# A change to a kernel

A Trainium2 kernel in raw Bass. Each change is traced through the code before it is run; then its result is given, and at the end why.

## The inputs

The reference program's inputs, by name, type and shape:

~~~text
x: float32 [6250, 256]
src: int32 [100000]
dst: int32 [100000]
edge_attr_64: float32 [100000, 64]
edge_type_6: int32 [100000]
edge_weight: float32 [100000]
node_type_3: int32 [6250]
L0_gnn_ln_g: float32 [256]
L0_gnn_ln_b: float32 [256]
L0_gnn_Wq: float32 [256, 256]
L0_gnn_bq: float32 [256]
L0_gnn_Wk: float32 [256, 256]
L0_gnn_bk: float32 [256]
L0_gnn_Wv: float32 [256, 256]
L0_gnn_bv: float32 [256]
L0_gnn_Wo: float32 [256, 256]
L0_gnn_bo: float32 [256]
L0_gnn_Wdk: float32 [256, 64]
L0_gnn_bdk: float32 [256]
L0_gnn_Wdv: float32 [256, 64]
L0_gnn_bdv: float32 [256]
L1_gnn_Wk: float32 [3, 256, 256]
L1_gnn_bk: float32 [3, 256]
L1_gnn_Wq: float32 [3, 256, 256]
L1_gnn_bq: float32 [3, 256]
L1_gnn_Wv: float32 [3, 256, 256]
L1_gnn_bv: float32 [3, 256]
L1_gnn_Wa: float32 [3, 256, 256]
L1_gnn_ba: float32 [3, 256]
L1_gnn_rel_pri: float32 [6, 4]
L1_gnn_rel_att: float32 [6, 4, 64, 64]
L1_gnn_rel_msg: float32 [6, 4, 64, 64]
L1_gnn_skip: float32 [3]
L1_gnn_ln_g: float32 [3, 256]
L1_gnn_ln_b: float32 [3, 256]
~~~

## The kernel

This version passes the check below. Parts that the changes do not touch are left out, as marked.

~~~python
from contextlib import ExitStack
import numpy as np
import concourse.bass as bass
from concourse import mybir
F32 = mybir.dt.float32
F32R = mybir.dt.float32r
BF16 = mybir.dt.bfloat16
I32 = mybir.dt.int32
ALU = mybir.AluOpType
ACT = mybir.ActivationFunctionType
AX = mybir.AxisListType.X
ds = bass.ds
P = 128
N, E, D, R = 6250, 100000, 256, 64
TYPES, RELS, HEADS = 3, 6, 4
DK = D // HEADS
HALF = D // P
EPS = 1e-5
CUTOFF = 5.0
SUB = 21
SEG = SUB * RELS
PER_GROUP = 6
# ... lines 23 to 27 left out
MINIS = E // MINI
# ... lines 29 to 31 left out
T0, T1 = 4, 3
CH0, CH1 = T0 * P, T1 * P
U = 8
BIG = 2.0 ** 100
FLOOR = -1e25
MIN_STEPS = 3
PARTS = 3
Q_ROW = PARTS * D + 2
SUB_ROWS, SUB_COLS = 100, 3
assert SUB_ROWS * SUB_COLS == SUBS and REAL_PARTS * PER_PART == E
class Item:
    def __init__(self, i, off, unroll):
        self.i, self.off, self.unroll = i, off, unroll
    def slot(self, depth):
        return self.off % depth
    def prev(self, n=1):
        return Item(self.i, self.off - n, self.unroll)
# ... lines 49 to 57 left out
def wait(eng, sem, item, lag=0, per=1, extra=0):
    value = item.count(lag, per, extra)
    if not (isinstance(value, int) and value <= 0):
        eng.wait_ge(sem, value)
# ... lines 62 to 85 left out
def run_chunks(eng, steps, stages):
    most = max(lag for lag, _ in stages)
    for s in range(2 * U):
        for lag, f in stages:
            if s >= lag:
                f(Item(s // U, s % U - lag, U))
    with eng.Fori(2, steps) as i:
        for u in range(U):
            for lag, f in stages:
                f(Item(i, u - lag, U))
    for e in range(most):
        for lag, f in stages:
            if e < lag:
                f(Item(steps, e - lag, U))
def halves(ap):
    return ap.rearrange("(c p) n -> p c n", p=P)
def build(nc, x, rec, edge_feat_t, node_type, w0, out):
    with ExitStack() as top:
        def sem(name):
            return nc.alloc_semaphore(name=name)
        def sems(name, n):
            return [sem(f"{name}{k}") for k in range(n)]
        def keep(name, shape, dt=F32):
            return top.enter_context(nc.sbuf_tensor(name, shape, dt))
# ... lines 110 to 122 left out
        ident = keep("ident", [P, P])
        iota = keep("iota", [P, GROUP])
        eps, one, minus_big = keep("eps", [P, 1]), keep("one", [P, 1]), keep("minus_big", [P, 1])
# ... lines 126 to 129 left out
        before = nc.snapshot_sems()
# ... lines 131 to 142 left out
def prepare(nc, c):
    sem = c["sem"]
    w0 = c["w0"]
    with ExitStack() as ctx:
        def sb(name, shape, dt=F32):
            return ctx.enter_context(nc.sbuf_tensor(name, shape, dt))
# ... lines 149 to 159 left out
        junk = sb("junk", [SUB_ROWS, MINIS])
# ... lines 161 to 173 left out
        with nc.Block() as block:
# ... lines 175 to 197 left out
            def _(act):
                act.wait_ge(clipped, 1)
                act.wait_ge(filled, 1)
                act.activation(cosine[:], clip[:], ACT.Sin, bias=half_pi[:],
                               scale=-float(np.pi) / CUTOFF).then_inc(cosine_ready, 1)
# ... lines 203 to 268 left out
def nodes_0(nc, c):
    sem, sems = c["sem"], c["sems"]
    w0 = c["w0"]
    UN = 4
    with ExitStack() as ctx:
        def sb(name, shape, dt=F32):
            return ctx.enter_context(nc.sbuf_tensor(name, shape, dt))
        def ps(name, shape):
            return ctx.enter_context(nc.psum_tensor(name, shape, F32))
# ... lines 278 to 311 left out
        held = sem("node0_held")
        with nc.Block() as block:
# ... lines 314 to 358 left out
            def _(act):
                act.wait_ge(w_loaded, 80)
                def root(a):
                    def f(it):
                        k = it.slot(4)
                        wait(act, mean_ready[a], it)
                        wait(act, shift_ready[a], it, 4)
                        act.activation(std[a][k][:], mv[a][k][:, 1:2], ACT.Sqrt,
                                       bias=c["eps"][0:GROUP, :]).then_inc(std_ready[a], 1)
                    return f
                def relu(it):
# ... lines 370 to 373 left out
                    act.activation(hs[k][:], xs[k][:], ACT.Relu, bias=shift[0][k][:],
                                   scale=rstd[0][k][:]).then_inc(h_ready, 1)
                def norm(it):
# ... lines 377 to 379 left out
                    act.activation(xn[k][:], hs[k][:], ACT.Identity, bias=shift[1][k][:],
                                   scale=rstd[1][k][:]).then_inc(xn_ready, 1)
                def affine(it):
# ... lines 383 to 385 left out
                    for j in range(HALF):
                        act.activation(xnT[k][:, j, :], xnT_p[k % 2][:, j, :], ACT.Identity, bias=beta_t[:, j:j + 1],
                                       scale=gamma_t[:, j:j + 1]).then_inc(xnT_ready, 1)
# ... lines 389 to 412 left out
                    def f(it):
                        k = it.slot(4)
                        if a == 0:
                            wait_slot(dve, x_loaded, it)
                        else:
                            wait(dve, h_ready, it)
                        dve.bn_stats(stat[a][k][:], src[k][:]).then_inc(stat_ready[a], 1)
                    return f
                def moments(a):
                    def f(it):
                        k = it.slot(4)
                        wait(dve, stat_ready[a], it)
                        dve.sem_inc(held, 1)
                        wait(dve, shift_ready[a], it, 4)
                        dve.sem_inc(held, 1)
                        dve.bn_aggr(mv[a][k][:], stat[a][k][:]).then_inc(mean_ready[a], 1)
                    return f
                def inverse(a):
                    def f(it):
                        k = it.slot(4)
                        wait(dve, std_ready[a], it)
                        wait(dve, h_ready if a == 0 else xn_ready, it, 4)
                        dve.reciprocal(rstd[a][k][:], std[a][k][:]).then_inc(rstd_ready[a], 1)
                    return f
                def offset(a):
                    def f(it):
                        k = it.slot(4)
                        wait(dve, rstd_ready[a], it)
                        dve.scalar_tensor_tensor(shift[a][k][:], mv[a][k][:, 0:1], -1.0, rstd[a][k][:],
                                                 ALU.mult, ALU.mult).then_inc(shift_ready[a], 1)
# ... lines 443 to 484 left out
def edges_0(nc, c):
    sem, sems = c["sem"], c["sems"]
    w0 = c["w0"]
    with ExitStack() as ctx:
        def sb(name, shape, dt=F32):
            return ctx.enter_context(nc.sbuf_tensor(name, shape, dt))
        def ps(name, shape):
            return ctx.enter_context(nc.psum_tensor(name, shape, F32))
# ... lines 493 to 506 left out
        hot = [sb(f"hot{k}", [P, T0, GROUP]) for k in range(4)]
        hotT = [sb(f"hotT{k}", [GROUP, T0, P], BF16) for k in range(2)]
# ... lines 509 to 516 left out
        qe_p = ps("qe_p", [P, T0, D])
        hotT_p = ps("hotT_p", [GROUP, T0, P])
        sum_p = ps("sum_p", [GROUP, 2, D])
# ... lines 520 to 523 left out
        local_ready, hot_ready = sem("local_ready"), sem("hot_ready")
        hotT_turned, hotT_ready = sem("hotT_turned"), sem("hotT_ready")
# ... lines 526 to 529 left out
        stored, held = sem("total_stored"), sem("edge0_held")
# ... lines 531 to 533 left out
        with nc.Block() as block:
            @block.sync
            def _(sp):
# ... lines 537 to 540 left out
                steps = chunk_steps(sp, c["steps0"])
# ... lines 542 to 575 left out
                def store(it):
# ... lines 577 to 580 left out
                    wait(sp, stored, it, 1, per=16)
                    sp.sem_inc(held, 1)
                    sp.dma_start(c["agg_d"][ds(b * GROUP, GROUP), :], total[k][:]).then_inc(stored, 16)
                run_chunks(sp, steps, ((0, load), (5, store)))
                sp.wait_ge(stored, Item(steps, -1, U).count(per=16))
                sp.sem_inc(held, 1)
                sp.wait_ge(c["w1_loaded"], 16 * len(c["w1"]))
            @block.gpsimd
            def _(pool):
                steps = chunk_steps(pool, c["steps0"])
                def gather(it):
                    k = it.slot(U)
                    wait_slot(pool, loaded, it, LOADS)
                    pool.sem_inc(held, 1)
                    wait(pool, msg_ready, it, U)
                    pool.sem_inc(held, 1)
# ... lines 597 to 601 left out
                def split_rest(it):
                    k, s = it.slot(2), it.slot(U)
                    wait(pool, lead_ready, it, per=2)
                    pool.sem_inc(held, 1)
                    wait(pool, gates_summed, it, 2, per=T0)
                    pool.sem_inc(held, 1)
# ... lines 608 to 611 left out
            def _(act):
                steps = chunk_steps(act, c["steps0"])
                def split_lead(it):
                    k, s = it.slot(2), it.slot(U)
                    wait_slot(act, loaded, it, LOADS)
                    wait(act, gates_summed, it, 2, per=T0)
                    act.copy(parts[k][0:R, :], feat[s][:]).then_inc(lead_ready, 1)
                    act.copy(lead[k][0:R, :], feat[s][:]).then_inc(lead_ready, 1)
                def hot_out(it):
                    k = it.slot(2)
                    wait(act, hotT_turned, it)
                    wait(act, qe_ready, it, 2)
                    act.copy(hotT[k][:], hotT_p[:]).then_inc(hotT_ready, 1)
# ... lines 625 to 637 left out
            def _(dve):
# ... lines 639 to 654 left out
                steps = chunk_steps(dve, c["steps0"])
                def locate(it):
# ... lines 657 to 661 left out
                    wait(dve, hot_ready, it, 2)
                    dve.tensor_scalar(local[k][:], rec[s][:, :, 1], first_of(s), None,
                                      ALU.subtract).then_inc(local_ready, 1)
                def one_hot(it):
                    wait(dve, local_ready, it)
                    wait(dve, msg_summed, it, 4)
                    dve.tensor_tensor(hot[it.slot(4)][:],
                                      c["iota"][:].rearrange("p (o n) -> p o n", o=1).to_broadcast([P, T0, GROUP]),
                                      local[it.slot(2)][:].rearrange("p (t o) -> p t o", o=1).to_broadcast(
                                          [P, T0, GROUP]), ALU.is_equal).then_inc(hot_ready, 1)
                def q_times_k(it):
# ... lines 673 to 675 left out
                    dve.tensor_tensor(qk[k][:], qe_p[:], kv[s][:, :, 0:D], ALU.mult).then_inc(qk_ready, 1)
                def scores(it):
                    k = it.slot(2)
                    wait(dve, gates_ready, it, per=T0)
                    dve.sem_inc(held, 1)
                    wait(dve, qk_ready, it)
                    dve.sem_inc(held, 1)
# ... lines 683 to 686 left out
                def add_total(it):
                    k, s = it.slot(2), it.slot(U)
                    wait(dve, msg_summed, it)
                    wait(dve, stored, it, U, per=16)
                    wait(dve, total_ready, it, 1)
                    dve.scalar_tensor_tensor(total[s][:], total[it.prev().slot(U)][:], keep[s][:],
                                             sum_p[:, k, :], ALU.mult, ALU.add).then_inc(total_ready, 1)
                def weights(it):
# ... lines 695 to 708 left out
            def _(pe):
                pe.wait_ge(w_ready, 1)
                steps = chunk_steps(pe, c["steps0"])
                def turn(it):
                    wait(pe, hot_ready, it)
                    wait(pe, hotT_ready, it, 1)
                    for t in range(T0):
                        ins = pe.transpose(hotT_p[:, t, :], hot[it.slot(4)][:, t, :], c["ident"][:])
                    ins.then_inc(hotT_turned, 1)
# ... lines 718 to 726 left out
                def q_of_edges(it):
                    k, s = it.slot(2), it.slot(U)
                    wait(pe, hotT_ready, it)
# ... lines 730 to 744 left out
def nodes_1(nc, c):
    sem, sems = c["sem"], c["sems"]
    w0 = c["w0"]
    UN = 4
    KINDS = TYPES * HALF
    with ExitStack() as ctx:
        def sb(name, shape, dt=F32):
            return ctx.enter_context(nc.sbuf_tensor(name, shape, dt))
        def ps(name, shape):
            return ctx.enter_context(nc.psum_tensor(name, shape, F32))
# ... lines 755 to 761 left out
        bias = [sb(f"b_kvq{k}", [GROUP, 3 * D]) for k in range(4)]
# ... lines 763 to 800 left out
        held = sem("node1_held")
        LOADS = 4
        with nc.Block() as block:
            @block.sync
            def _(sp):
                def load(it):
# ... lines 807 to 809 left out
                    sp.sem_inc(held, 1)
                    wait(sp, kinds_ready, it, 4)
                    sp.sem_inc(held, 1)
# ... lines 813 to 842 left out
            def _(pool):
                def gather(it):
                    k = it.slot(4)
                    wait_slot(pool, loaded, it, LOADS)
                    pool.sem_inc(held, 1)
                    wait(pool, q_ready, it, 4)
                    pool.sem_inc(held, 1)
# ... lines 850 to 859 left out
            def _(act):
                act.copy(w_lead[:], w_raw[:]).then_inc(w_lead_ready, 1)
                act.wait_ge(scaled, RELS * HALF)
                act.copy(a_lead[:], a_raw[:]).then_inc(w_lead_ready, 1)
                def agg_out(it):
# ... lines 865 to 867 left out
                    act.copy(aggT[k][:], aggT_p).then_inc(aggT_ready, 1)
                def root(it):
# ... lines 870 to 872 left out
                    act.activation(std[k][:], mv[k][:, 1:2], ACT.Sqrt, bias=c["eps"][0:GROUP, :]).then_inc(std_ready, 1)
                def relu(it):
# ... lines 875 to 879 left out
                    act.activation(h1[k][:], x1[k][:], ACT.Relu, bias=shift[k][:], scale=rstd[k][:]).then_inc(h1_ready, 1)
                def h_lead(it):
# ... lines 882 to 884 left out
                    act.copy(hT_lead[k][:], hT[k][:]).then_inc(hT_lead_ready, 1)
                def q_lead(it):
# ... lines 887 to 889 left out
                    act.copy(qT_lead[k][:], qT_p).then_inc(qT_lead_ready, 1)
                def rel_first_part(it):
# ... lines 892 to 895 left out
                    for pair in range(PAIRS):
                        act.copy(qrel[k][:, 2 * pair:2 * pair + 2, 0, :], rel_p[pair][:]).then_inc(rel_first, 1)
                def rel_second_part(it):
                    k = it.slot(2)
                    wait(act, rel_left, it)
                    act.copy(qrel[k][:, :, 1, :], qrel_rest[k][:]).then_inc(rel_second, 1)
# ... lines 902 to 904 left out
            def _(dve):
# ... lines 906 to 921 left out
                def residual(it):
# ... lines 923 to 926 left out
                    dve.tensor_tensor(x1[k][:], agg_p[0:GROUP, 1, :], xh[k][:], ALU.add).then_inc(x1_ready, 1)
# ... lines 928 to 930 left out
                    dve.sem_inc(held, 1)
                    wait(dve, shift_ready, it, 4)
                    dve.sem_inc(held, 1)
                    dve.bn_aggr(mv[k][:], stat[k][:]).then_inc(mean_ready, 1)
                def scale(it):
# ... lines 936 to 956 left out
                def kvq_out(it):
# ... lines 958 to 962 left out
                    dve.tensor_tensor(kv[k][:], kv_p[:], bias[k][:, 0:2 * D], ALU.add).then_inc(kv_ready, 1)
                    wait(dve, q_summed, it)
                    wait(dve, qT_turned, it, 2)
                    dve.tensor_tensor(q[it.slot(2)][:], q_p[0:GROUP, 0, :], bias[k][:, 2 * D:3 * D],
                                      ALU.add).then_inc(q_ready, 1)
# ... lines 968 to 984 left out
            def _(pe):
# ... lines 986 to 1006 left out
                def project(it):
# ... lines 1008 to 1019 left out
                    sum_parts(kv_p[:], slice(0, 2 * D)).then_inc(kv_summed, 1)
                    wait(pe, qT_split, it, 1)
                    sum_parts(q_p[0:GROUP, 0, :], slice(2 * D, 3 * D)).then_inc(q_summed, 1)
                def turn_q(it):
                    wait(pe, q_ready, it)
                    for j in range(HALF):
                        ins = pe.transpose(qT_p[:, j, :], q[it.slot(2)][:, j * P:(j + 1) * P],
                                           c["ident"][0:GROUP, 0:GROUP])
                    ins.then_inc(qT_turned, 1)
                def relate(it):
# ... lines 1030 to 1032 left out
                    for pair in range(PAIRS):
                        rels = slice(2 * pair, 2 * pair + 2)
# ... lines 1035 to 1041 left out
                                        (7, relate)), UN)
def edges_1(nc, c):
    sem, sems = c["sem"], c["sems"]
    w0 = c["w0"]
    Q1_ROW = PARTS * D
    with ExitStack() as ctx:
        def sb(name, shape, dt=F32):
            return ctx.enter_context(nc.sbuf_tensor(name, shape, dt))
        def ps(name, shape, dt=F32):
# ... lines 1051 to 1069 stand in the diff
        peak_rest = [sb(f"peak_rest{k}", [SEG, HEADS]) for k in range(2)]
# ... lines 1071 to 1095 stand in the diff
        LOADS = 3
        with nc.Block() as block:
# ... lines 1098 to 1104 stand in the diff
                used = [sp.alloc_register(f"used1{k}") for k in range(U)]
                sp.reg_mov(blk, 0)
                sp.reg_mov(k_in, 0)
                def load(it):
                    k = it.slot(U)
                    b = sp.snap(blk, min_val=0, max_val=SUBS)
                    sp.reg_load((first, n), c["runs1"][0:1, ds(b, 1), :])
                    sp.reg_mul(at, k_in, CH1 // MINI)
                    sp.reg_add(at, at, first)
                    sp.reg_mul(at, at, MINI)
                    edge = sp.snap(at, min_val=0, max_val=EP - CH1)
# ... lines 1116 to 1119 left out
                    wait(sp, acc_ready, it, U)
                    sp.sem_inc(held, 1)
                    sp.dma_start(rec[k][:], c["rec_d"][ds(edge, CH1), :].rearrange("(p t) f -> p t f", t=T1)
                                 ).then_inc(loaded[k], 16)
                    sp.dma_start(qrel[k][:], c["qrel_d"][ds(sub * SEG, SEG), :]).then_inc(loaded[k], 16)
                    sp.dma_start(par[k][:], w0["par1"][ds(flag * P, P), ds(sub * 2, 2)]).then_inc(loaded[k], 16)
# ... lines 1126 to 1132 left out
                def store(it):
                    k = it.slot(U)
                    b = sp.snap(used[k], min_val=0, max_val=SUBS)
                    wait(sp, acc_ready, it)
                    sp.sem_inc(held, 1)
                    wait(sp, stored, it, 1, per=16)
                    sp.sem_inc(held, 1)
# ... lines 1140 to 1142 left out
                sp.wait_ge(stored, Item(steps, -1, U).count(per=16))
                sp.sem_inc(held, 1)
            @block.gpsimd
            def _(pool):
                pool.wait_ge(filled, U + 1)
                steps = chunk_steps(pool, c["steps1"])
                def gather(ts):
                    def f(it):
                        k = it.slot(U)
                        if ts[0] == 0:
                            wait_slot(pool, loaded, it, LOADS)
                            pool.sem_inc(held, 1)
                            wait(pool, wv_ready, it, U)
                            pool.sem_inc(held, 1)
                        for t in ts:
                            pool.indirect_dma_start(
                                kv[k][:, t, :], None, c["kv1_d"],
                                bass.IndirectOffsetOnAxis(ap=rec[k][:, t, 0:1].bitcast(I32), axis=0)
                            ).then_inc(gathered[k], 16)
                    return f
                def lead_part(j):
                    def f(it):
                        k = it.slot(2)
                        if j == 0:
                            hold(pool, held, score_ready, it.count())
                            wait(pool, partsT_turned, it, 2)
                            pool.sem_inc(held, 1)
                        else:
                            hold(pool, held, split_ready, it.count(1, 4, 2 * j))
                        src = score[it.slot(4)] if j == 0 else rest[k][j - 1]
                        pool.tensor_copy(parts[k][:, :, j, :], src[:]).then_inc(split_ready, 1)
                    return f
                def rest_part(j):
                    def f(it):
                        k = it.slot(2)
                        pool.wait_ge(split_ready, it.count(1, 4, 2 * j + 1))
                        src = score[it.slot(4)] if j == 0 else rest[k][j - 1]
                        if j == 0:
                            pool.tensor_tensor(rest[k][0][:], src[:], parts[k][:, :, j, :],
                                               ALU.subtract).then_inc(split_ready, 1)
                        else:
                            pool.tensor_tensor(parts[k][:, :, j + 1, :], src[:], parts[k][:, :, j, :],
                                               ALU.subtract).then_inc(split_ready, 1)
                    return f
                def fade_acc(it):
                    s, last = it.slot(U), it.prev().slot(U)
                    hold(pool, held, fade_ready, it.count())
                    wait(pool, acc_ready, it, 1)
                    pool.sem_inc(held, 1)
                    pool.tensor_tensor(faded[it.slot(2)][:], acc[last][:], fade[s][:].rearrange(
                        "s (h o) -> s h o", o=1).to_broadcast([SEG, HEADS, DK + 1]), ALU.mult).then_inc(faded_ready, 1)
                run_chunks(pool, steps, ((0, gather((0,))), (2, lead_part(0)), (2, rest_part(0)), (2, lead_part(1)),
                                         (2, rest_part(1)), (0, gather((1,))), (5, fade_acc), (0, gather((2,)))))
# ... lines 1196 to 1211 stand in the diff
                    wait(act, summed, it, 2)
                    act.activation(wv[k][:, :, :, DK], diff[k][:], ACT.Exp).then_inc(weight_ready, 1)
                    wait(act, drop_ready, it)
                    wait(act, faded_ready, it, U)
                    act.activation(fade[s][:], drop[s][:], ACT.Exp).then_inc(fade_ready, 1)
                def values(t):
                    def f(it):
                        k, s = it.slot(2), it.slot(U)
                        if t == 0:
                            wait(act, weight_ready, it)
                            wait_slot(act, gathered, it, T1)
                        for h in range(HEADS):
                            ins = act.activation(wv[k][:, t, h, 0:DK], kv[s][:, t, D + h * DK:D + (h + 1) * DK],
                                                 ACT.Copy, scale=wv[k][:, t, h, DK:DK + 1])
                        if t == T1 - 1:
                            ins.then_inc(wv_ready, 1)
                    return f
# ... lines 1229 to 1236 stand in the diff
                for k in range(U):
                    dve.memset(peak[k][:], 0.0)
                    dve.memset(acc[k][:], 0.0).then_inc(filled, 1)
                dve.tensor_copy(identity[:], c["ident"][:]).then_inc(filled, 1)
                dve.wait_ge(filled, U + 1)
                steps = chunk_steps(dve, c["steps1"])
                def one_hot(it):
                    s = it.slot(U)
                    wait_slot(dve, loaded, it, LOADS)
                    wait(dve, summed, it, U)
                    dve.scalar_tensor_tensor(
                        hot[s][:], c["iota"][:].rearrange("p (o n) -> p o n", o=1).to_broadcast([P, T1, SEG]),
                        par[s][:, 0:1], rec[s][:, :, 2:3].to_broadcast([P, T1, SEG]),
                        ALU.add, ALU.is_equal).then_inc(hot_ready, 1)
                def q_times_k(it):
                    k, s = it.slot(2), it.slot(U)
                    wait(dve, qe_ready, it)
                    wait_slot(dve, gathered, it, T1)
                    wait(dve, score_ready, it, 2)
                    dve.tensor_tensor(qk[k][:].rearrange("p t h e -> p t (h e)"), qe_p[:, 0:T1, :], kv[s][:, :, 0:D],
                                      ALU.mult).then_inc(qk_ready, 1)
                def scores(it):
# ... lines 1259 to 1272 stand in the diff
                    wait(dve, peak_ready, it, 1)
                    dve.tensor_tensor(old[s][:], peak[it.prev().slot(U)][:],
                                      par[s][0:SEG, 1:2].to_broadcast([SEG, HEADS]), ALU.add).then_inc(old_ready, 1)
# ... lines 1276 to 1282 stand in the diff
                def peak_drop(it):
                    s = it.slot(U)
                    wait(dve, peak_ready, it)
                    wait(dve, fade_ready, it, U)
                    dve.tensor_tensor(drop[s][:], old[s][:], peak[s][:], ALU.subtract).then_inc(drop_ready, 1)
                def peak_part(j):
                    def f(it):
# ... lines 1290 to 1296 stand in the diff
                            dve.wait_ge(peak_split, it.count(1, 4, 1))
                            dve.tensor_tensor(peak_rest[k][:], peak[s][:], peak_parts[k][:, 0, :],
                                              ALU.subtract).then_inc(peak_split, 1)
                        elif j == 2:
                            dve.wait_ge(peak_split, it.count(1, 4, 2))
                            dve.tensor_scalar(peak_parts[k][:, 1, :], peak_rest[k][:], 1.0, None,
                                              ALU.mult).then_inc(peak_split, 1)
                        else:
                            dve.wait_ge(peak_split, it.count(1, 4, 3))
# ... lines 1306 to 1335 stand in the diff
                    wait(pe, qk_ready, it, 1)
                    for t in range(T1):
                        for j in range(PARTS):
                            ins = pe.matmul(qe_p[:, t, :], hotT[k][:, t * P:(t + 1) * P],
                                            qrel[s][:, j * D:(j + 1) * D], start=j == 0, stop=j == PARTS - 1)
                    ins.then_inc(qe_ready, 1)
                def turn_parts(it):
                    k = it.slot(2)
                    wait(pe, split_ready, it, per=4)
                    wait(pe, partsT_ready, it, 1)
                    for t in range(T1):
                        ins = pe.transpose(partsT_p[:, t * P:(t + 1) * P],
                                           parts[k][:, t].rearrange("p j h -> p (j h)"), identity[:])
# ... lines 1349 to 1385 stand in the diff
    w0 = c["w0"]
    UN = 8
    with ExitStack() as ctx:
        def sb(name, shape, dt=F32):
            return ctx.enter_context(nc.sbuf_tensor(name, shape, dt))
        def ps(name, shape):
            return ctx.enter_context(nc.psum_tensor(name, shape, F32))
        m_rel = sb("m_rel", [P, RELS, HALF, P])
# ... lines 1394 to 1398 left out
        acc = [sb(f"acc_in{k}", [SEG, PER_GROUP, HEADS, DK + 1]) for k in range(2)]
# ... lines 1400 to 1407 left out
        mass = [sb(f"mass_o{k}", [SEG, PER_GROUP, HEADS]) for k in range(2)]
# ... lines 1409 to 1435 left out
        spread_ready, count_summed, count_ready = sem("spread_o"), sem("count_summed"), sem("count_ready")
# ... lines 1437 to 1444 left out
        stored, held = sems("out_stored", UN), sem("out_held")
# ... lines 1446 to 1454 left out
        with nc.Block() as block:
            @block.sync
            def _(sp):
# ... lines 1458 to 1460 left out
                def load(it):
# ... lines 1462 to 1464 left out
                    sp.sem_inc(held, 1)
                    wait(sp, mean_pool, it, 2)
                    sp.sem_inc(held, 1)
# ... lines 1468 to 1485 left out
            def _(pool):
                def gather(it):
                    k = it.slot(UN)
                    wait_slot(pool, loaded, it, LOADS)
                    pool.sem_inc(held, 1)
                    wait(pool, affine_ready, it, UN)
                    pool.sem_inc(held, 1)
# ... lines 1493 to 1496 left out
                    pool.tensor_tensor(xh[k][:], x1[k][:], h1[k][:], ALU.add).then_inc(xh_ready, 1)
# ... lines 1498 to 1505 left out
                def means(it):
                    k = it.slot(2)
                    wait(pool, inv_ready, it)
                    wait(pool, meanT_turned, it, 2, per=PAIRS)
                    weigh(pool, k, slice(DVE_SUBS, PER_GROUP)).then_inc(mean_pool, 1)
                def affine(it):
# ... lines 1512 to 1515 left out
                    pool.tensor_tensor(normed[k][:], normed[k][:], beta_less[k][:], ALU.add).then_inc(affine_ready, 1)
                run_stages(pool, GROUPS, ((5, affine), (0, gather), (0, means), (2, less_h)), UN)
            @block.scalar
            def _(act):
# ... lines 1520 to 1530 left out
                def root(it):
# ... lines 1532 to 1534 left out
                    act.activation(std[k][:], mv[k][:, 1:2], ACT.Sqrt, bias=c["eps"][0:GROUP, :]).then_inc(std_ready, 1)
                def norm(it):
# ... lines 1537 to 1539 left out
                    act.activation(normed[k][:], mixed[k][:], ACT.Identity, bias=shift[k][:],
                                   scale=rstd[k][:]).then_inc(normed_ready, 1)
                run_stages(act, GROUPS, ((1, turn_out), (4, norm), (3, root)), UN)
            @block.vector
            def _(dve):
# ... lines 1545 to 1547 left out
                def kinds(it):
# ... lines 1549 to 1556 left out
                    dve.sem_inc(held, 1)
                    dve.tensor_tensor_reduce(row_kind[k][:], row_kind[k][:], gain[0:GROUP, :], 1.0, 0.0, ALU.mult,
                                             ALU.add, alpha[k][:]).then_inc(alpha_ready, 1)
                def inverses(it):
# ... lines 1561 to 1563 left out
                    dve.tensor_scalar(mass[k][:], acc[k][:, :, :, DK], 0.5, None, ALU.max).then_inc(mass_ready, 1)
                    wait(dve, count_summed, it, 2)
                    dve.tensor_scalar(here[k][:], acc[k][:, :, 0, DK], 0.5, None, ALU.is_gt).then_inc(here_ready, 1)
                def means(it):
# ... lines 1568 to 1572 left out
                    dve.tensor_tensor(spread[k][:], same_node[:].rearrange("s (o n) -> s o n", o=1).to_broadcast(
                        [SEG, PER_GROUP, SUB]), here[k][:].rearrange("s (j o) -> s j o", o=1).to_broadcast(
                        [SEG, PER_GROUP, SUB]), ALU.mult).then_inc(spread_ready, 1)
                    wait(dve, inv_ready, it)
                    wait(dve, meanT_turned, it, 2, per=PAIRS)
                    weigh(dve, k, slice(0, DVE_SUBS)).then_inc(mean_ready, 1)
# ... lines 1579 to 1605 left out
                def transform(it):
# ... lines 1607 to 1610 left out
                    dve.scalar_tensor_tensor(trans[k][:], trans_p[:], per_rel[k][:], ba_less[k][:],
                                             ALU.mult, ALU.add).then_inc(trans_ready, 1)
                def mix(it):
# ... lines 1614 to 1616 left out
                    dve.scalar_tensor_tensor(mixed[k][:], trans[k][:], alpha[k][:], h1[k][:],
                                             ALU.mult, ALU.add).then_inc(mixed_ready, 1)
# ... lines 1619 to 1622 left out
                def variance(it):
                    k = it.slot(UN)
                    wait(dve, stat_ready, it)
                    dve.sem_inc(held, 1)
                    wait(dve, shift_ready, it, UN)
                    dve.sem_inc(held, 1)
                    dve.bn_aggr(mv[k][:], stat[k][:]).then_inc(var_ready, 1)
                def scale(it):
# ... lines 1631 to 1639 left out
                def finish(it):
# ... lines 1641 to 1645 left out
                    dve.scalar_tensor_tensor(res[k][:], normed[k][:], count[k][:, 1:2], xh[k][:],
                                             ALU.mult, ALU.add).then_inc(res_ready, 1)
# ... lines 1648 to 1651 left out
            def _(pe):
                pe.wait_ge(w_loaded, 16 * WEIGHTS)
                pe.wait_ge(filled, 1)
                def turn(it):
                    k = it.slot(2)
                    wait(pe, spread_ready, it)
# ... lines 1658 to 1662 left out
                    for pair in range(PAIRS):
                        if pair == 0:
                            wait(pe, meanT_act, it, 1, per=2)
# ... lines 1666 to 1675 left out
                def relate(it):
                    k = it.slot(2)
                    wait(pe, meanT_act, it, per=2)
# ... lines 1679 to 1695 left out
def device_arrays(a):
    def f(name):
        return np.ascontiguousarray(a[name])
# ... lines 1699 to 1718 left out
    spread_head = np.zeros((PARTS, HEADS, HEADS, SEG), np.float32)
    for h in range(HEADS):
        spread_head[:, h, h, :] = 1.0
    return {
        "x": padded(f("x"), NP),
        "rec": rec,
        "edge_feat_t": np.ascontiguousarray(padded(f("edge_attr_64"), EP).T),
        "node_type": padded(f("node_type_3").astype(np.int32, copy=False), NP)[None, :],
        "w_qkv": np.concatenate([f("L0_gnn_Wq").T, f("L0_gnn_Wk").T, f("L0_gnn_Wv").T], 1),
        "b_qkv": np.concatenate([f("L0_gnn_bq"), f("L0_gnn_bk"), f("L0_gnn_bv")])[None, :],
        "b_o": f("L0_gnn_bo")[None, :],
        "gamma_t": np.ascontiguousarray(f("L0_gnn_ln_g").reshape(HALF, P).T),
        "beta_t": np.ascontiguousarray(f("L0_gnn_ln_b").reshape(HALF, P).T),
        "w_edge": np.concatenate([f("L0_gnn_Wdk").T, f("L0_gnn_Wdv").T], 1),
        "b_edge": np.concatenate([f("L0_gnn_bdk"), f("L0_gnn_bdv")])[None, :],
        "ident": np.eye(P, dtype=np.float32),
        "iota": np.arange(GROUP, dtype=np.float32)[None, :],
        "begin": np.ascontiguousarray((SUB * np.arange(SUBS, dtype=np.float32)).reshape(SUB_COLS, SUB_ROWS).T),
        "w_o": f("L0_gnn_Wo").T,
        "w_kvq1": np.concatenate([f("L1_gnn_Wk"), f("L1_gnn_Wv"), f("L1_gnn_Wq")], 2).reshape(TYPES * D, 3 * D),
        "b_kvq1": np.concatenate([f("L1_gnn_bk"), f("L1_gnn_bv"), f("L1_gnn_bq")], 1),
        "a_rel": a_rel,
        "m_rel": m_rel,
        "prior": prior,
        "par1": par1.reshape(2 * P, 2 * SUBS),
        "spread_head": spread_head.reshape(PARTS * HEADS, HEADS, SEG).astype(mybir.dt.np(BF16)),
# ... lines 1745 to 1751 stand in the diff
    import concourse.bacc as bacc
    from concourse.bass_utils import run_bass_kernel_spmd
    nc = bacc.Bacc("TRN2", target_bir_lowering=False, num_devices=1)
    arrays, aps = {}, {}
    for name, v in device_arrays(inputs).items():
        v = np.ascontiguousarray(v)
        arrays["in_" + name] = v
        aps[name] = nc.dram_tensor("in_" + name, v.shape, mybir.dt.from_np(v.dtype), kind="ExternalInput").ap()
# ... lines 1760 to 1763 left out
~~~

## The check

Each version is built for the chip and then run in the instruction-level simulator with its race detector on. The run must end, and the outputs must be finite and agree with the reference within bounds. A version can fail by a data race, a semaphore race, a deadlock, NaN or inf, wrong values, a read of memory that it has not written, or a refusal by the build. The simulator fills memory that was never written with NaN and refuses most reads of bytes that still belong to an earlier tile.

## Change 1, to the kernel above

~~~diff
--- before.py
+++ after.py
@@ -1051,19 +1051,19 @@
             return ctx.enter_context(nc.psum_tensor(name, shape, dt))
         spread_head = sb("spread_head", [HEADS * PARTS, HEADS, SEG], BF16)
         identity = sb("ident_bf16", [P, P], BF16)
-        mask_diag = sb("mask_diag", [P, P], BF16)
         rec = [sb(f"rec1{k}", [P, T1, 4]) for k in range(U)]
         qrel = [sb(f"qrel1{k}", [SEG, Q1_ROW], BF16) for k in range(U)]
         par = [sb(f"par1{k}", [P, 2]) for k in range(U)]
         kv = [sb(f"kv1c{k}", [P, T1, 2 * D]) for k in range(U)]
         hot = [sb(f"hot1{k}", [P, T1, SEG]) for k in range(U)]
-        cold = [sb(f"cold1{k}", [P, T1, SEG], BF16) for k in range(4)]
+        mask = [sb(f"mask{k}", [SEG, CH1]) for k in range(4)]
         hotT = [sb(f"hotT1{k}", [SEG, CH1], BF16) for k in range(4)]
         qk = [sb(f"qk1{k}", [P, T1, HEADS, DK]) for k in range(2)]
         score = [sb(f"score{k}", [P, T1, HEADS]) for k in range(4)]
         rest = [[sb(f"score_rest{k}{j}", [P, T1, HEADS]) for j in range(PARTS - 1)] for k in range(2)]
         parts = [sb(f"score_parts{k}", [P, T1, PARTS, HEADS], BF16) for k in range(2)]
         partsT = [sb(f"score_partsT{k}", [PARTS * HEADS, CH1], BF16) for k in range(2)]
+        junk = [sb(f"masked_scores{k}", [SEG, HEADS, CH1]) for k in range(2)]
         top = [sb(f"top{k}", [SEG, HEADS]) for k in range(U)]
         old = [sb(f"old{k}", [SEG, HEADS]) for k in range(U)]
         peak = [sb(f"peak{k}", [SEG, HEADS]) for k in range(U)]
@@ -1071,25 +1071,32 @@
         peak_parts = [sb(f"peak_parts{k}", [SEG, PARTS, HEADS], BF16) for k in range(2)]
         drop = [sb(f"drop{k}", [SEG, HEADS]) for k in range(U)]
         fade = [sb(f"fade{k}", [SEG, HEADS]) for k in range(U)]
+        of_edge = [sb(f"of_edge{k}", [P, T1, HEADS]) for k in range(2)]
         diff = [sb(f"diff{k}", [P, T1, HEADS]) for k in range(2)]
         wv = [sb(f"wv{k}", [P, T1, HEADS, DK + 1]) for k in range(2)]
         faded = [sb(f"faded{k}", [SEG, HEADS, DK + 1]) for k in range(2)]
         acc = [sb(f"acc{k}", [SEG, HEADS, DK + 1]) for k in range(U)]
         qe_p = ps("qe1_p", [P, 4, D])
-        score_p = ps("score_p", [SEG, T1, HEADS, P])
-        turned_p = ps("turned_p", [P, 1024], BF16)
-        partsT_p, coldT_p = turned_p[0:PARTS * HEADS, 0:CH1], turned_p[0:SEG, 512:512 + CH1]
-        peak_p = ps("peak_p", [P, T1, HEADS])
-        sum_p = ps("sum1_p", [SEG, HEADS, DK + 1])
+        score_p = ps("score_p", [SEG, HEADS, CH1])
+        hotT_p = ps("hotT1_p", [SEG, CH1])
+        small_p = ps("small_p", [P, 512])
+        SUM_COLS = HEADS * (DK + 1)
+        sum_p = small_p[0:SEG, 0:SUM_COLS].rearrange("s (h e) -> s h e", h=HEADS)
+        peak_p = small_p[:, SUM_COLS:SUM_COLS + T1 * PARTS * HEADS].rearrange("p (t j) -> p t j", t=T1)
+        partsT_p = ps("partsT_p", [PARTS * HEADS, CH1], BF16)
+        BANK = 512
+        PIECES = [(h, slice(max(lo - h * CH1, 0), min(lo + BANK - h * CH1, CH1)))
+                  for lo in range(0, HEADS * CH1, BANK) for h in range(HEADS)
+                  if h * CH1 < lo + BANK and (h + 1) * CH1 > lo]
         const_loaded, filled = sem("edge1_consts"), sem("edge1_filled")
         loaded, gathered = sems("edge1_loaded", U), sems("kv1_gathered", U)
-        hot_ready, cold_ready, coldT_turned, hotT_ready = sem("hot1"), sem("cold1"), sem("coldT1"), sem("hotT1")
+        hot_ready, hotT_turned, hotT_ready, mask_ready = sem("hot1"), sem("hotT1_turned"), sem("hotT1"), sem("mask1")
         qe_ready, qk_ready, score_ready = sem("qe1"), sem("qk1"), sem("score1")
         split_ready = sem("score_split")
         partsT_turned, partsT_ready, spread_ready = sem("partsT_turned"), sem("partsT_ready"), sem("score_spread")
         top_ready, old_ready, peak_ready, drop_ready = sem("top_ready"), sem("old_ready"), sem("peak_ready"), sem("drop_ready")
         peak_split = sem("peak_split")
-        of_edge_ready, diff_ready = sem("peak_of_edge"), sem("diff_ready")
+        spread_back, of_edge_ready, diff_ready = sem("peak_spread_back"), sem("peak_of_edge"), sem("diff_ready")
         weight_ready, fade_ready, wv_ready = sem("weight1"), sem("fade_ready"), sem("wv_ready")
         summed, faded_ready, acc_ready = sem("wv_summed"), sem("faded_ready"), sem("acc_ready")
         stored, held = sem("acc_stored"), sem("edge1_held")
@@ -1098,7 +1105,6 @@
             @block.sync
             def _(sp):
                 sp.dma_start(spread_head[:], w0["spread_head"]).then_inc(const_loaded, 16)
-                sp.dma_start(mask_diag[:], w0["mask_diag"]).then_inc(const_loaded, 16)
                 steps = chunk_steps(sp, c["steps1"])
                 blk, k_in, first, n, at, row, later, done = (sp.alloc_register(name + "1") for name in (
                     "blk", "k_in", "first", "n", "at", "row", "later", "done"))
@@ -1196,16 +1202,14 @@
             @block.scalar
             def _(act):
                 steps = chunk_steps(act, c["steps1"])
-                def colds(it):
-                    wait(act, hot_ready, it)
-                    wait(act, spread_ready, it, 4)
-                    act.activation(cold[it.slot(4)][:], hot[it.slot(U)][:], ACT.Identity, bias=c["one"][:],
-                                   scale=-1.0).then_inc(cold_ready, 1)
                 def transposed_hot(it):
-                    wait(act, coldT_turned, it)
-                    wait(act, of_edge_ready, it, 4)
-                    act.activation(hotT[it.slot(4)][:], coldT_p, ACT.Identity, bias=c["one"][0:SEG, :],
-                                   scale=-1.0).then_inc(hotT_ready, 1)
+                    wait(act, hotT_turned, it)
+                    wait(act, spread_back, it, 4)
+                    act.copy(hotT[it.slot(4)][:], hotT_p[:]).then_inc(hotT_ready, 1)
+                def masks(it):
+                    wait(act, top_ready, it, 4, per=HEADS)
+                    act.activation(mask[it.slot(4)][:], hotT_p[:], ACT.Identity, bias=c["minus_big"][0:SEG, :],
+                                   scale=BIG).then_inc(mask_ready, 1)
                 def weights(it):
                     k, s = it.slot(2), it.slot(U)
                     wait(act, diff_ready, it)
@@ -1229,8 +1233,8 @@
                 def partsT_out(it):
                     wait(act, partsT_turned, it)
                     wait(act, spread_ready, it, 2)
-                    act.copy(partsT[it.slot(2)][:], partsT_p).then_inc(partsT_ready, 1)
-                run_chunks(act, steps, ((4, weights), (0, colds), (4, values(0)), (1, transposed_hot), (4, values(1)),
+                    act.copy(partsT[it.slot(2)][:], partsT_p[:]).then_inc(partsT_ready, 1)
+                run_chunks(act, steps, ((4, weights), (1, transposed_hot), (4, values(0)), (1, masks), (4, values(1)),
                                         (2, partsT_out), (4, values(2))))
             @block.vector
             def _(dve):
@@ -1259,14 +1263,21 @@
                     wait(dve, qk_ready, it)
                     wait(dve, diff_ready, it, 4)
                     dve.tensor_reduce(score[it.slot(4)][:], qk[it.slot(2)][:], AX, ALU.add).then_inc(score_ready, 1)
-                def maxima(it):
-                    s = it.slot(U)
-                    wait(dve, spread_ready, it)
-                    dve.sem_inc(held, 1)
-                    wait(dve, peak_ready, it, U)
-                    dve.sem_inc(held, 1)
-                    dve.tensor_reduce(top[s][:], score_p[:].rearrange("s t h e -> s h t e"),
-                                      mybir.AxisListType.XY, ALU.max).then_inc(top_ready, 1)
+                def maxima(h):
+                    def f(it):
+                        k, s = it.slot(2), it.slot(U)
+                        if h == 0:
+                            wait(dve, spread_ready, it)
+                            dve.sem_inc(held, 1)
+                            wait(dve, mask_ready, it)
+                            dve.sem_inc(held, 1)
+                            wait(dve, top_ready, it, 2, per=HEADS)
+                            dve.sem_inc(held, 1)
+                            wait(dve, peak_ready, it, U)
+                            dve.sem_inc(held, 1)
+                        dve.tensor_tensor_reduce(junk[k][:, h, :], score_p[:, h, :], mask[it.slot(4)][:], 1.0, -BIG,
+                                                 ALU.add, ALU.max, top[s][:, h:h + 1]).then_inc(top_ready, 1)
+                    return f
                 def old_peak(it):
                     s = it.slot(U)
                     wait(dve, drop_ready, it, U)
@@ -1276,7 +1287,7 @@
                 def new_peak(it):
                     s = it.slot(U)
                     wait(dve, old_ready, it)
-                    wait(dve, top_ready, it)
+                    wait(dve, top_ready, it, per=HEADS)
                     wait(dve, peak_split, it, U, per=4)
                     dve.scalar_tensor_tensor(peak[s][:], top[s][:], FLOOR, old[s][:], ALU.max,
                                              ALU.max).then_inc(peak_ready, 1)
@@ -1290,7 +1301,7 @@
                         k, s = it.slot(2), it.slot(U)
                         if j == 0:
                             wait(dve, peak_ready, it)
-                            wait(dve, of_edge_ready, it, 2)
+                            wait(dve, spread_back, it, 2)
                             dve.tensor_scalar(peak_parts[k][:, 0, :], peak[s][:], 1.0, None,
                                               ALU.mult).then_inc(peak_split, 1)
                         elif j == 1:
@@ -1306,30 +1317,36 @@
                             dve.tensor_tensor(peak_parts[k][:, 2, :], peak_rest[k][:], peak_parts[k][:, 1, :],
                                               ALU.subtract).then_inc(peak_split, 1)
                     return f
+                def peak_back(it):
+                    wait(dve, spread_back, it)
+                    wait(dve, diff_ready, it, 2)
+                    dve.tensor_reduce(of_edge[it.slot(2)][:], peak_p.rearrange("p t (j h) -> p t h j", j=PARTS),
+                                      AX, ALU.add).then_inc(of_edge_ready, 1)
                 def below_peak(it):
                     wait(dve, of_edge_ready, it)
                     wait(dve, weight_ready, it, 2)
-                    dve.tensor_tensor(diff[it.slot(2)][:], score[it.slot(4)][:], peak_p[:],
+                    dve.tensor_tensor(diff[it.slot(2)][:], score[it.slot(4)][:], of_edge[it.slot(2)][:],
                                       ALU.subtract).then_inc(diff_ready, 1)
                 def add_acc(it):
                     wait(dve, summed, it)
                     wait(dve, faded_ready, it)
                     wait(dve, stored, it, U, per=16)
-                    dve.tensor_tensor(acc[it.slot(U)][:], faded[it.slot(2)][:], sum_p[:], ALU.add).then_inc(acc_ready, 1)
-                run_chunks(dve, steps, ((2, q_times_k), (4, below_peak), (2, scores), (3, old_peak), (0, one_hot),
-                                        (3, maxima), (5, add_acc), (3, new_peak), (3, peak_drop), (3, peak_part(0)),
+                    dve.tensor_tensor(acc[it.slot(U)][:], faded[it.slot(2)][:], sum_p, ALU.add).then_inc(acc_ready, 1)
+                run_chunks(dve, steps, ((4, peak_back), (2, q_times_k), (4, below_peak), (2, scores), (3, old_peak),
+                                        (0, one_hot), (3, maxima(0)), (3, maxima(1)), (3, maxima(2)), (3, maxima(3)),
+                                        (5, add_acc), (3, new_peak), (3, peak_drop), (3, peak_part(0)),
                                         (3, peak_part(1)), (3, peak_part(2)), (3, peak_part(3))))
             @block.tensor
             def _(pe):
-                pe.wait_ge(const_loaded, 32)
+                pe.wait_ge(const_loaded, 16)
                 pe.wait_ge(filled, U + 1)
                 steps = chunk_steps(pe, c["steps1"])
-                def turn_cold(it):
-                    wait(pe, cold_ready, it)
-                    wait(pe, hotT_ready, it, 1)
+                def turn_hot(it):
+                    wait(pe, hot_ready, it)
+                    wait(pe, mask_ready, it, 1)
                     for t in range(T1):
-                        ins = pe.transpose(coldT_p[:, t * P:(t + 1) * P], cold[it.slot(4)][:, t, :], identity[:])
-                    ins.then_inc(coldT_turned, 1)
+                        ins = pe.transpose(hotT_p[:, t * P:(t + 1) * P], hot[it.slot(U)][:, t, :], c["ident"][:])
+                    ins.then_inc(hotT_turned, 1)
                 def q_of_edges(it):
                     k, s = it.slot(4), it.slot(U)
                     wait(pe, hotT_ready, it)
@@ -1349,37 +1366,31 @@
                     ins.then_inc(partsT_turned, 1)
                 def spread(it):
                     k = it.slot(2)
-                    wait(pe, cold_ready, it)
-                    wait(pe, top_ready, it, 1)
-                    for t in range(T1):
-                        pe.matmul(score_p[:, t], cold[it.slot(4)][:, t, :],
-                                  mask_diag[:].rearrange("p (o e) -> p o e", o=1).to_broadcast([P, HEADS, P]),
-                                  start=True, stop=False)
                     wait(pe, partsT_ready, it)
-                    for t in range(T1):
-                        for h in range(HEADS):
-                            ins = pe.matmul(score_p[:, t, h, :], spread_head[:, h, :], partsT[k][:, t * P:(t + 1) * P],
-                                            start=False, stop=h == HEADS - 1)
+                    wait(pe, top_ready, it, 1, per=HEADS)
+                    for h, cols in PIECES:
+                        ins = pe.matmul(score_p[:, h, cols], spread_head[:, h, :], partsT[k][:, cols],
+                                        start=True, stop=True)
                     ins.then_inc(spread_ready, 1)
                 def peaks_of_edges(it):
                     k = it.slot(4)
                     wait(pe, peak_split, it, per=4)
-                    wait(pe, diff_ready, it, 1)
+                    wait(pe, of_edge_ready, it, 1)
                     for t in range(T1):
-                        for j in range(PARTS):
-                            ins = pe.matmul(peak_p[:, t, :], hotT[k][:, t * P:(t + 1) * P],
-                                            peak_parts[it.slot(2)][:, j, :], start=j == 0, stop=j == PARTS - 1)
-                    ins.then_inc(of_edge_ready, 1)
+                        ins = pe.matmul(peak_p[:, t, :], hotT[k][:, t * P:(t + 1) * P],
+                                        peak_parts[it.slot(2)][:].rearrange("s j h -> s (j h)"), start=True, stop=True)
+                    ins.then_inc(spread_back, 1)
                 def sum_values(it):
                     k, s = it.slot(2), it.slot(U)
                     wait(pe, wv_ready, it)
                     wait(pe, hot_ready, it)
                     wait(pe, acc_ready, it, 1)
+                    wait(pe, of_edge_ready, it.prev(-1))
                     for t in range(T1):
-                        ins = pe.matmul(sum_p[:], hot[s][:, t, :], wv[k][:, t].rearrange("p h e -> p (h e)"),
+                        ins = pe.matmul(sum_p, hot[s][:, t, :], wv[k][:, t].rearrange("p h e -> p (h e)"),
                                         start=t == 0, stop=t == T1 - 1)
                     ins.then_inc(summed, 1)
-                run_chunks(pe, steps, ((5, sum_values), (1, turn_cold), (1, q_of_edges), (2, turn_parts),
+                run_chunks(pe, steps, ((5, sum_values), (1, turn_hot), (1, q_of_edges), (2, turn_parts),
                                        (3, peaks_of_edges), (2, spread)))
 def nodes_out(nc, c):
     sem, sems = c["sem"], c["sems"]
@@ -1745,7 +1756,6 @@
         "w_a": f("L1_gnn_Wa").reshape(TYPES * D, D),
         "typed": np.concatenate([f("L1_gnn_ba"), f("L1_gnn_ln_g"), f("L1_gnn_ln_b")], 1),
         "skip": f("L1_gnn_skip")[None, :],
-        "mask_diag": (-BIG * np.eye(P, dtype=np.float32)).astype(mybir.dt.np(BF16)),
         "same_node": (np.arange(SEG)[:, None] // RELS == np.arange(SUB)).astype(np.float32),
     }
 def kernel(**inputs):
~~~

### Trace

1. Hunks in the diff's order.
 - Buffers: `mask_diag` and `cold` go. `mask` (4 slots of [126, 384] f32), `junk` (2 of [126, 4, 384] f32) and `of_edge` (2 of [128, 3, 4]) come.
 - PSUM: `score_p` becomes [126, 4, 384] and `hotT_p` is f32. `small_p` holds both `sum_p` and `peak_p`, and `partsT_p` stands alone. `PIECES` cuts columns at banks.
 - Semaphores: `cold_ready` and `coldT_turned` go. `hotT_turned`, `mask_ready` and `spread_back` come, and `of_edge_ready` moves to the vector engine.
 - sync: one constant load fewer.
 - scalar: `colds` out, `transposed_hot` rewritten, `masks` in.
 - vector: `maxima(h)` makes four increments of `top_ready`; `peak_back` is new; `below_peak` reads `of_edge`; stage tuple changed.
 - tensor: `const_loaded` wait 32 to 16, `turn_hot`, `spread`, `peaks_of_edges`, a new wait in `sum_values`.
 - host: the `mask_diag` array goes.

2. Constants. Two loads made 32; one remains, and `pe.wait_ge(const_loaded, 16)` agrees. No printed line still reads `mask_diag` or `cold`. `minus_big` is an existing `keep` buffer; its fill lies in left-out lines.

3. PSUM space. `qe1_p` is 4096 B (2 banks), `score_p` 4·384·4 = 6144 B (3 banks), `hotT_p` 1536 B, `small_p` 2048 B, `partsT_p` 768 B. With each tensor in banks of its own that is 2+3+1+1+1 = 8, exactly the eight banks. `small_p` columns: `SUM_COLS` = 4·65 = 260, then 3·3·4 = 36, ending at 296 of 512. It fits.

4. Does any matmul cross a bank? `PIECES`: bank 0 takes h0 0:384 and h1 0:128; bank 1 takes h1 128:384 and h2 0:256; bank 2 takes h2 256:384 and h3 0:384. Each output stays in one bank and all 1536 columns are covered. Every piece has `start=True, stop=True`, so nothing accumulates. The Trainium skill's PSUM page says `first_mm` clears bits over the bank, not data, so finished neighbours keep their values.

5. Operands. `tensor_tensor_reduce` takes one PSUM input (`score_p`) and one SBUF input (`mask`), within the one-PSUM-input rule. Its argument order matches the call in `nodes_out`. `hotT_p` gets an f32 transpose of f32 `hot` with f32 `ident`, and the bf16 `partsT_p` gets bf16 `parts` with bf16 `identity`. SBUF grows by 6144 + 12288 + 96 − 3072 − 256 = 15200 B per partition. The visible large buffers of this section (`kv` 49152, `qrel` 12288, `hot` 12096, `junk` 12288, `acc` 8320, the rest smaller) stay near 120 KB. The kept tensors are partly left out, so the full total cannot be formed.

6. Values. `masks` computes BIG·hot − BIG: 0 for a member edge, −BIG otherwise. The max then runs over score + mask, starting at −BIG, and `new_peak` floors with `FLOOR`. The quantity sought is the same as before.

7. `hotT_p` reuse. `turn_hot(i)` waits `mask_ready` for i−1. The scalar engine runs `transposed_hot(i)` and then `masks(i)` in the same step, strict FIFO, so the last reader's increment covers both reads. `masks` has no `hotT_turned` wait, but the earlier stage of the same step on the same queue has it. `mask[k]` is reused after `top_ready` at i−4 with per=4; `hotT[k]` after `spread_back` at i−4, whose matmuls follow `q_of_edges` on the tensor engine. This closes.

8. Can the shared `small_p` bank collide? At step s the tensor engine issues `sum_values(s-5)` first and `peaks_of_edges(s-3)` later.
 - Peak read against sum write: `wait(pe, of_edge_ready, it.prev(-1))` with it = s−5 asks for `peak_back(s-4)`, the last peak read issued so far. Ordered.
 - Sum read against peak write: `peaks_of_edges(s-3)` waits for all four `peak_split` increments of s−3. In the vector stage tuple `(5, add_acc)` stands before the `peak_part` stages, and that queue is strict FIFO, so the read by `add_acc(s-5)` precedes them.
 - This rests on the `prev(-1)` wait, so its value needs counting.

9. What does `prev(-1)` count? `prev` returns `Item(self.i, self.off - n, self.unroll)`, so n = −1 raises the index by one. `count` is left out, but its uses fix it. `it.count(1, 4, 2 * j + 1)` must be 1 for item 0, j = 0, giving (index + 1 − lag)·per + extra. `Item(steps, -1, U).count(per=16)` is the total of all stores, so for n = 8·steps items the last index n−1 counts n. Hence `it.prev(-1)` on item i waits for `of_edge_ready` ≥ i + 2.

10. First trip: s = 5, `sum_values(0)` waits for 2, meaning `peak_back(0)` and `peak_back(1)`. `peak_back(1)` is the first vector stage of step 5 and needs `spread_back` ≥ 2 from `peaks_of_edges(1)`, issued in tensor step 4. Met. Middle trip, s = 20: `sum_values(15)` waits for 17, from `peak_back(16)` in vector step 20, which needs `peaks_of_edges(16)` from tensor step 19. Met. No steady-state cycle appears.

11. Last trips. `run_chunks` on the tensor engine has most = 5 and drains e = 0..4. `sum_values` runs there with `Item(steps, e - 5, U)`, items n−5 to n−1. At e = 3, item n−2 waits for n: `peak_back(n-1)` runs in the vector drain at e = 3 and meets it. At e = 4, item n−1 becomes `Item(steps, 0, U)`, value n + 1.

12. Can the count reach n + 1? The only printed increment is `.then_inc(of_edge_ready, 1)` in `peak_back`, lag 4. It runs 2U − 4 times in the prologue, U·(steps − 2) in the loop and 4 in the drain, total 8·steps = n. The increment formerly on the tensor engine now goes to `spread_back`. The helper `wait` only skips integer values ≤ 0 and does not clamp at the end. The left-out lines within this section's blocks belong to the sync engine's load and store.

13. Consequence: the last `sum_values` never issues and `summed` stops at n − 1. `add_acc(n-1)` waits at `wait(dve, summed, it)`, so `acc_ready` stops too. On sync, `store(n-1)` waits `acc_ready` for it. The block cannot end.

14. Remaining places. `diff` reads `of_edge` after `of_edge_ready`, and `of_edge[k]` is rewritten after `diff_ready` at i−2. `junk[k]` and `top` reuse are guarded by `top_ready` at i−2 and `peak_ready` at i−8. `spread` rewrites `score_p` only after all four `top_ready` increments of i−1. No other fault shows.

15. Weighing: buffers, banks and values hold in the printed lines. The look-ahead wait in `sum_values` has no successor for the final item, on every schedule. Forecast: the run hangs in the drain of `edges_1`, with `of_edge_ready` at n against a wait for n + 1. The residual doubt is the left-out body of `count`.

Verdict before the run: it deadlocks (chance of passing: 5 in 100).

### Result

The version deadlocked.

~~~text
DeadlockException: Deadlock detected!
simulate(): machine quiescent with 17 timeline(s) still parked — deadlock:
  The program has branches, so an instruction said to be still to come may never run.
  Core 0: PE is stuck at I-15510 (Matmult, kernel.py:1390): peak_of_edge (Sem184) is 312 and must be >= 313. Everything found on this core that adds to it has run; DVE I-14431 (TensorReduce, kernel.py:1323) is the last in program order.
  Core 0: ACT is stuck at I-15519 (EventSemaphore, just before kernel.py:1532): barrier_Pool_Activation_PE_DVE_SP_release (Sem97) is 0 and must be >= 1. PL I-15528 (EventSemaphore) would add 4, but comes 1 instruction after I-15527, where PL is stuck; 1 more instruction would add to it.
  Core 0: DVE is stuck at I-14442 (EventSemaphore, just before kernel.py:1334): wv_summed (Sem189) is 311 and must be >= 312. PE I-15512 (Matmult, kernel.py:1390) would add 1, but comes 2 instructions after I-15510, where PE is stuck.
  Core 0: SP is stuck at I-11428 (EventSemaphore, just after kernel.py:1146): acc_ready (Sem191) is 311 and must be >= 312. DVE I-14446 (TensorTensor, kernel.py:1334) would add 1, but comes 2 instructions after I-14442, where DVE is stuck.
  Core 0: PL is stuck at I-15527 (EventSemaphore, just af
~~~

## Trying a fix

Steps 9 to 13 found this: PE holds `peak_of_edge` at 312 against 313, the n against n + 1 of step 12; DVE's `wv_summed` and SP's `acc_ready`, both 311 against 312, follow. A lag-4 wait stage keeps the bank order and ends with `peak_back`.

~~~diff
--- before.py
+++ after.py
@@ -1386,10 +1386,11 @@
                     wait(pe, hot_ready, it)
                     wait(pe, acc_ready, it, 1)
-                    wait(pe, of_edge_ready, it.prev(-1))
                     for t in range(T1):
                         ins = pe.matmul(sum_p, hot[s][:, t, :], wv[k][:, t].rearrange("p h e -> p (h e)"),
                                         start=t == 0, stop=t == T1 - 1)
                     ins.then_inc(summed, 1)
-                run_chunks(pe, steps, ((5, sum_values), (1, turn_hot), (1, q_of_edges), (2, turn_parts),
+                def peaks_read(it):
+                    wait(pe, of_edge_ready, it)
+                run_chunks(pe, steps, ((4, peaks_read), (5, sum_values), (1, turn_hot), (1, q_of_edges), (2, turn_parts),
                                        (3, peaks_of_edges), (2, spread)))
 def nodes_out(nc, c):
~~~

At tensor step s, `peaks_read` waits for `peak_back(s-4)`, the value `sum_values(s-5)` asked for. Its last wait is for n in drain e = 3, and queue order covers `sum_values(n-1)` at e = 4. The one added wait, in step 4, needs `peaks_of_edges(0)` from step 3, so no cycle forms. No buffer or increment changes. The hang may have hidden wrong values or a late race, a small risk. Chance of passing: 90 in 100.

The patched version passed the check.

The run confirms that no `of_edge_ready` wait now passes the total, and that the block ends with agreeing values; the patched version was not run on a chip. The patch cures the fault: values 1 to n replace 2 to n + 1, and `small_p` stays shared. Only the wait for 1 in step 4 is order that no `sum_values` needs. It gives up no part of the change. Skipping the wait for the last item would be another place.

## Why change 1 failed

The rule comes from the code: a wait must not ask for more than the total of its increments, and `wait` does not clamp at the end of the run. Before the change `sum_p` and `peak_p` were separate PSUM tensors, so `sum_values` needed no look-ahead.

A chip would likely hang too (not run): the Trainium skill's page on debugging hangs lists unsatisfiable semaphore waits as a cause.

The trace in hindsight. The forecast was right. Step 11 decided it, with the total in step 12. One slip, in step 5: "6144 + 12288 + 96 − 3072 − 256 = 15200" takes 3072 for `cold`, but counted in tensor bytes like the other terms 4·3·126·2 is 3024, so the growth in tensor bytes is 15248 B; nothing hung on it. Step 9 inferred the left-out `count` from its uses, and the message settles that doubt. The full SBUF total, which step 5 could not form because some tensors are left out, was no obstacle: the program was built and ran. Step 14 named no second fault, and the patched version keeps those lines and passes.

To carry over. When a pipelined stage gains a wait on a later item's semaphore, as with `it.prev(-1)`, work out the value for the last item in the drain and compare it with the total number of increments.
